# A change to a kernel

A Trainium2 kernel in Tile for eight cores. Each change is traced through the code before it is run; then its result is given, and at the end why.

## The inputs

From the reference program:

~~~python
kernel_name = 'mk_adj_resnorm_d1_adj_1024_4cbaf3'
_drawn_inputs = setup_float32
def setup_float32(seed: int = 0):
    np.random.seed(seed)
    _w = jnp.asarray
    def _rec_inputs():
        import jax
        import jax.numpy as jnp
        _gk = jax.random.key(0)
        x = -0.0002928 + 1 * jax.random.normal(jax.random.fold_in(_gk, 1), (4096, 1024), jnp.float32)
        _w = (1.0 + jnp.arange(4096, dtype=jnp.float32)) ** -0.5
        _w = _w / _w.mean()
        _pij = jnp.clip(0.0078125 * _w[:, None] * _w[None, :], 0.0, 1.0)
        _a = jax.random.uniform(jax.random.fold_in(_gk, 2), (4096, 4096)) < _pij
        _af = _a.astype(jnp.float32)
        adj = _af
        return x, adj
    x, adj = _rec_inputs()
    def _L0_gnn_setup():
        import jax, jax.numpy as jnp
        import numpy as np
        N = 4096
        D_IN = 1024
        H = 16
        DH = D_IN // H
        ALPHA = 0.2
        MASK_VAL = -65500.0
        key = jax.random.key(0)
        ks = jax.random.split(key, 7)
        x = jax.random.normal(ks[0], (N, D_IN), dtype=jnp.float32)
        adj = jax.random.randint(ks[1], (N, N), 0, 2).astype(jnp.float32)
        s = 1.0 / np.sqrt(D_IN)
        W_seq = jax.random.normal(ks[2], (D_IN, D_IN), dtype=jnp.float32) * s
        a1 = jax.random.normal(ks[3], (DH,), dtype=jnp.float32) / np.sqrt(DH)
        a2 = jax.random.normal(ks[4], (DH,), dtype=jnp.float32) / np.sqrt(DH)
        W_out = jax.random.normal(ks[5], (D_IN, D_IN), dtype=jnp.float32) * s
        b_out = jax.random.normal(ks[6], (D_IN,), dtype=jnp.float32) * 0.01
        return {'x': x, 'adj': adj, 'W_seq': W_seq, 'a1': a1, 'a2': a2, 'W_out': W_out, 'b_out': b_out}
    _L0_gnn_all = _L0_gnn_setup()
    _L0_gnn_in = {k: v for k, v in _L0_gnn_all.items() if k in ('W_seq', 'a1', 'a2', 'W_out', 'b_out', )}
    del _L0_gnn_all
    return {
        "x": x,
        "adj": adj,
        "L0_gnn_W_seq": _L0_gnn_in["W_seq"],
        "L0_gnn_a1": _L0_gnn_in["a1"],
        "L0_gnn_a2": _L0_gnn_in["a2"],
        "L0_gnn_W_out": _L0_gnn_in["W_out"],
        "L0_gnn_b_out": _L0_gnn_in["b_out"],
    }
def setup_float32(seed=0):
    import zlib
    import numpy as np
    out = dict(_drawn_inputs(seed))
    spreads = {}
    factors = {'L0_gnn_b_out': 6.155}
    for name, (base, spread) in spreads.items():
        noise = np.random.default_rng([zlib.crc32(name.encode()), seed]).standard_normal(out[name].shape)
        drawn = base * np.exp(spread * noise) if base else spread * noise
        out[name] = jnp.asarray(drawn.astype(out[name].dtype))
    for name, factor in factors.items():
        out[name] = (out[name] * factor).astype(out[name].dtype)
    return out
def setup_inputs():
    return {k: jnp.asarray(v).astype(jnp.bfloat16) for k, v in setup_float32(0).items()}
~~~

## The kernel

This version passes the check below.

~~~python
from contextlib import ExitStack
from concourse import bass, mybir
from concourse import replica_groups as RG
from concourse.libnrt import PhysicalAddress, get_dma_mask_from_physical
from concourse.masks import make_identity
A = mybir.ActivationFunctionType
O = mybir.AluOpType
AX = mybir.AxisListType
BF = mybir.dt.bfloat16
F32 = mybir.dt.float32
P = 128
H = 16
DH = 64
E1 = 65
NG = 4
HG = H // NG
VW = HG * E1
GW = 4 * (VW + HG) + 2 * (VW + HG) + 2
SCORE_LIMIT = 30.0
DEN_LIMIT = 1e-3
def input_shard_spec():
    return {"adj": (("core_a", "core_b", "hbm"), None)}
def kernel(tc, ins, outs):
    nc = tc.nc
    x, adj = ins["x"], ins["adj"]
    wseq, wout = ins["L0_gnn_W_seq"], ins["L0_gnn_W_out"]
    a1, a2, bout = ins["L0_gnn_a1"], ins["L0_gnn_a2"], ins["L0_gnn_b_out"]
    out = outs[0]
    groups = [list(range(8))]
    es = ExitStack()
    with es:
        keep = es.enter_context(tc.sbuf_pool(name="keep", bufs=1))
        ident = keep.tile([P, P], BF, name="ident")
        make_identity(nc, ident[:])
        ones = keep.tile([1, P], BF, name="ones")
        mh = keep.tile([P, 1], F32, name="mh")
        nc.vector.memset(mh[:], -0.5)
        chk = keep.tile([P, 16], F32, name="chk")
        flag = keep.tile([1, 1], mybir.dt.int32, name="flag")
        bo = keep.tile([1, 1024], BF, name="bo")
        R16 = keep.tile([P, 4, H], BF, name="R16")
        sk = keep.tile([P, 4, H, 2], F32, name="sk")
        Bf = keep.tile([P, 4, H], F32, name="Bf")
        Bp = keep.tile([P, 2, H], F32, name="Bp")
        abd = keep.tile([P, 2, 2], BF, name="abd")
        Wa = keep.tile([P, NG, 8, 16], BF, name="Wa")
        hidT = keep.tile([P, 8, 512], BF, name="hidT")
        adjD = keep.tile([P, 4, 5, 512], BF, name="adjD")
        adjX = keep.tile([P, 4, 3, 512], BF, name="adjX")
        An = keep.tile([P, 4, 4, 3, P], BF, name="An")
        Vs = [keep.tile([P, 8, GW], BF, name=f"V{g}") for g in range(NG)]
        Vf = [v[:].rearrange("p r f -> p (r f)") for v in Vs]
        W = Vf[3][:, 0:8192].rearrange("p (g k c) -> p g k c", g=NG, k=8)
        stg = [Vf[3][:, 8192:10752]] + [Vf[2][:, i * 2560:(i + 1) * 2560] for i in range(3)]
        stg = [v.rearrange("p (t j c) -> p t j c", t=4, j=5) for v in stg]
        xs = Vf[2][:, 7680:11776].rearrange("p (t c) -> p t c", t=4)
        rpool = es.enter_context(tc.sbuf_pool(name="rpool", bufs=3))
        body = ExitStack()
        prem = body.enter_context(tc.sbuf_pool(name="prem", bufs=1))
        work = body.enter_context(tc.sbuf_pool(name="work", bufs=4, reuse_waits="tile"))
        xw = body.enter_context(tc.sbuf_pool(name="xw", bufs=6, reuse_waits="tile"))
        small = body.enter_context(tc.sbuf_pool(name="small", bufs=2))
        psA = body.enter_context(tc.psum_pool(name="psA", bufs=2, reuse_waits="tile"))
        psX = body.enter_context(tc.psum_pool(name="psX", bufs=6, reuse_waits="tile"))
        def bank():
            px = psX.tile([P, 512], F32, name="px")
            return px[:]
        def bbank():
            return bank().bitcast(BF).rearrange("p (k c) -> p k c", k=8)
        nc.vector.memset(ones[:], 1.0)
        def vviews(g):
            full = Vs[g][:]
            V = full[:, :, 0:4 * VW].rearrange("p r (t h e) -> p r t h e", t=4, e=E1)
            o = 4 * VW
            C = full[:, :, o:o + 4 * HG].rearrange("p r (t h) -> p r t h", t=4)
            o += 4 * HG
            nC = full[:, :, o:o + 2 * HG].rearrange("p r (t h) -> p r t h", t=2)
            o += 2 * HG
            Vp = full[:, :, o:o + 2 * VW].rearrange("p r (t h e) -> p r t h e", t=2, e=E1)
            return V, C, nC, Vp
        def make_R(h):
            pr = bank()
            for t in range(4):
                nc.tensor.matmul(pr[:, t * P:(t + 1) * P], R16[:, t, h:h + 1].broadcast_to([P, P]), ident[:], start=True, stop=True)
            rb = rpool.tile([P, 512], BF, name="rb")
            nc.scalar.copy(rb[:], pr[:])
            return rb
        with body:
            xT = hidT
            adjDf = adjD[:].rearrange("p q j i -> p (q j i)")
            xsf = Vf[2][:, 7680:11776]
            WT = [v.rearrange("p (c k) -> p c k", c=2) for v in (adjDf[:, 7680:9728], xsf[:, 0:2048], xsf[:, 2048:4096], xsf[:, 0:2048])]
            wv = wseq.rearrange("(k p) c -> p k c", p=P)
            nc.vector.memset(abd[:], 0.0)
            pid = nc.sync.partition_id()
            nc.scalar.dma_start(out=W[:, 0], in_=wv[:, :, 0:256])
            for w, aw in ((0, a1), (1, a2)):
                for hh in range(2):
                    nc.scalar.dma_start(out=abd[hh * DH:(hh + 1) * DH, hh, w:w + 1], in_=aw[:, None])
            for t in range(0, 4, 2):
                nc.sync.dma_start(out=xs[:, t:t + 2, :], in_=x[bass.ds(pid * 512 + t * P, 2 * P), :].rearrange("(t p) c -> p t c", p=P))
            adv = adj.rearrange("(t p) (q c) -> p t q c", p=P, q=4)
            def load_adj(q, after=None):
                st = stg[q]
                for dst, lo, hi in ((An[:, :, q, 0:2, :].rearrange("p t j c -> p t (j c)"), 0, 256),
                                    (st[:, :, 0:2, :].rearrange("p t j c -> p t (j c)"), 256, 512),
                                    (An[:, :, q, 2, :], 512, 640),
                                    (st[:, :, 2:5, :].rearrange("p t j c -> p t (j c)"), 640, 1024)):
                    d = nc.sync.dma_start(out=dst, in_=adv[:, :, q, lo:hi])
                    if after is not None:
                        tc.add_manual_dep(d.ins, after.ins.name, mybir.DependencyInfo(mybir.DependencyClass.Sync, mybir.DependencyReason.DATA), reason="bulk load behind the first exchange")
            for q in range(2):
                load_adj(q)
            nc.sync.dma_start(out=W[:, 1], in_=wv[:, :, 256:512])
            flip = [1]
            def pcopy(dst, src):
                flip[0] ^= 1
                if flip[0]:
                    nc.scalar.copy(dst, src)
                else:
                    nc.vector.tensor_copy(dst, src)
            def W_T(g):
                for c2 in range(2):
                    pt = bbank()
                    for k in range(8):
                        nc.tensor.transpose(pt[:, k, :], W[:, g, k, c2 * P:(c2 + 1) * P], ident[:])
                    pcopy(WT[g][:, c2, :].rearrange("p (k j) -> p k j", k=8), pt)
            def W_a(g):
                psw = bank()[:, 0:64].rearrange("p (k c j) -> p k c j", k=8, c=2)
                for c2 in range(2):
                    for k in range(8):
                        nc.tensor.matmul(psw[:, k, c2, :], WT[g][:, c2, k * P:(k + 1) * P], abd[:].rearrange("p a b -> p (a b)"), start=True, stop=True)
                pw = psw.rearrange("p k c j -> p k (c j)")
                nc.vector.tensor_copy(Wa[:, g, :, 0:8], pw)
                nc.vector.tensor_tensor(Wa[:, g, :, 8:16], pw, Wa[:, g, :, 0:8], op=O.subtract)
            def scores(g):
                pssc = bank()[:, 0:64].rearrange("p (t c) -> p t c", t=4)
                for t in range(4):
                    for k in range(8):
                        nc.tensor.matmul(pssc[:, t], xT[:, k, t * P:(t + 1) * P], Wa[:, g, k, :], start=(k == 0), stop=(k == 7))
                hs = slice(g * HG, (g + 1) * HG)
                lo = small.tile([P, 4, 8], F32, name="lo")
                nc.scalar.copy(lo[:], pssc[:, :, 8:16])
                nc.vector.tensor_tensor(sk[:, :, hs, :].rearrange("p t h w -> p t (h w)"), pssc[:, :, 0:8], lo[:], op=O.add)
                s1v = sk[:, :, hs, 0]
                s2v = sk[:, :, hs, 1]
                mine = prem.tile([P, GW], BF, name=f"mine{g}")
                Vm = mine[:, 0:4 * VW].rearrange("p (t h e) -> p t h e", t=4, e=E1)
                o = 4 * VW
                Cm = mine[:, o:o + 4 * HG].rearrange("p (t h) -> p t h", t=4)
                o += 4 * HG
                nCm = mine[:, o:o + 2 * HG].rearrange("p (t h) -> p t h", t=2)
                o += 2 * HG
                Vp = mine[:, o:o + 2 * VW].rearrange("p (t h e) -> p t h e", t=2, e=E1)
                nc.scalar.activation(Bf[:, :, hs], s2v, A.Exp)
                nc.scalar.activation(Bp[:, :, hs], s2v[:, 0:2], A.Exp, scale=0.2)
                nc.scalar.activation(Cm, s2v, A.Exp, scale=-0.8)
                nc.scalar.copy(Vm[:, :, :, DH], Bf[:, :, hs])
                nc.scalar.copy(Vp[:, :, :, DH], Bp[:, :, hs])
                nc.gpsimd.tensor_scalar(nCm, Cm[:, 0:2, :], -1.0, None, op0=O.mult)
                nc.scalar.activation(R16[:, :, hs], s1v, A.Exp, scale=0.8)
                nc.gpsimd.memset(mine[:, GW - 2:GW], 0.0)
                if g == NG - 1:
                    sq = small.tile([P, 2, 4 * H], F32, name="sq")
                    nc.vector.tensor_tensor(sq[:].rearrange("p w n -> p n w"), sk[:].rearrange("p t h w -> p (t h) w"), sk[:].rearrange("p t h w -> p (t h) w"), op=O.mult)
                    nc.vector.tensor_reduce(out=mine[:, GW - 2:GW - 1], in_=sq[:, 1, :], op=O.max, axis=AX.X)
                    nc.vector.tensor_reduce(out=chk[:, 8:9], in_=sq[:, 0, :], op=O.max, axis=AX.X)
                return mine, Vm, Vp, hs
            W_T(0)
            for t in range(4):
                pt = bbank()
                for k in range(8):
                    nc.tensor.transpose(pt[:, k, :], xs[:, t, k * P:(k + 1) * P], ident[:])
                pcopy(xT[:, :, t * P:(t + 1) * P], pt)
                if t == 2:
                    W_a(0)
            def adjT(q):
                st = stg[q]
                for dst, src, n in ((adjD[:, q, 0:2], st[:, :, 0:2, :], 2), (adjD[:, q, 2:4], st[:, :, 2:4, :], 2),
                                    (adjD[:, q, 4:5], st[:, :, 4:5, :], 1), (adjX[:, q, 0:2], An[:, :, q, 0:2, :], 2),
                                    (adjX[:, q, 2:3], An[:, :, q, 2:3, :], 1)):
                    pt = bbank().rearrange("p (a t) c -> p a t c", a=2)
                    for jj in range(n):
                        for t in range(4):
                            nc.tensor.transpose(pt[:, jj, t, :], src[:, t, jj, :], ident[:])
                    pcopy(dst.rearrange("p a (t i) -> p a t i", t=4), pt[:, 0:n])
            rbs = {}
            last = [None]
            def seqV(g):
                mine, Vm, Vp, hs = scores(g)
                for th in range(2):
                    ps = bank().rearrange("p (t h e) -> p t h e", t=2, e=DH)
                    for t2 in range(2):
                        t = th * 2 + t2
                        for k in range(8):
                            nc.tensor.matmul(
                                ps[:, t2].rearrange("p h e -> p (h e)"), xT[:, k, t * P:(t + 1) * P],
                                W[:, g, k, :], start=(k == 0), stop=(k == 7))
                    tsl = slice(th * 2, th * 2 + 2)
                    last[0] = nc.vector.tensor_tensor(
                        Vm[:, tsl, :, 0:DH], ps, Bf[:, tsl, hs, None].broadcast_to([P, 2, HG, DH]), op=O.mult)
                    if th == 0:
                        nc.vector.tensor_tensor(
                            Vp[:, :, :, 0:DH], ps, Bp[:, :, hs, None].broadcast_to([P, 2, HG, DH]), op=O.mult)
                return mine
            def send(cc, i, g, mine):
                return cc.remote_dma_broadcast_einops(Vs[g][:], mine[:], remote_sem=cc.sems[i], repeat="R p f -> S p R f")
            hids = [None]
            hd = {}
            DJ = ((1, 2, 3), (1, 3, 4), (0, 2, 0), (0, 3, 1), (1, 1, 2))
            XJ = ((0, 0), (0, 1), (1, 0))
            def start_head(h):
                rb = rbs[h] if h in rbs else make_R(h)
                dg = work.tile([P, 4, P], BF, name="dg")
                nc.vector.tensor_tensor(dg[:], rb[:].rearrange("p (t i) -> p t i", t=4), ident[:, None, :].broadcast_to([P, 4, P]), op=O.mult)
                hd[h] = {"rb": rb, "dg": dg, "n": 0, "late": [], "acc": None}
            def stage_a(h, q):
                g, hh = divmod(h, HG)
                V, C, nC, Vp = vviews(g)
                d = hd[h]
                rb, dg = d["rb"], d["dg"]
                xt = []
                for xi, (dr, t) in enumerate(XJ):
                    rm = bank()
                    for ib in range(4):
                        nc.tensor.matmul(rm[:, ib * P:(ib + 1) * P], An[:, ib, q, xi, :], dg[:, ib, :], start=True, stop=True)
                    Tx = xw.tile([P, 512], BF, name="Tx")
                    nc.scalar.activation(Tx[:], rm, A.Relu, bias=nC[:, 2 * q + dr, t, hh:hh + 1])
                    xt.append(Tx)
                T = work.tile([P, 5, 512], BF, name="T")
                for dr, t, s in DJ:
                    nc.vector.tensor_scalar(T[:, s, :], rb[:], C[:, 2 * q + dr, t, hh:hh + 1], None, op0=O.max)
                    if s == 4:
                        nc.gpsimd.tensor_tensor(T[:, 3:5], T[:, 3:5], adjD[:, q, 3:5], op=O.mult)
                nc.vector.tensor_tensor(T[:, 0:3], T[:, 0:3], adjD[:, q, 0:3], op=O.mult)
                d[q] = (xt, T)
            def stage_b(h, q):
                g, hh = divmod(h, HG)
                V, C, nC, Vp = vviews(g)
                d = hd[h]
                xt, T = d.pop(q)
                if d["acc"] is None:
                    d["acc"] = psA.tile([P, 4, E1], F32, name="acc")
                acc = d["acc"]
                def mm(stat, mov):
                    for ib in range(4):
                        n = d["n"]
                        d["n"] += 1
                        nc.tensor.matmul(acc[:, ib, :], stat[:, ib * P:(ib + 1) * P], mov, start=(n == 0), stop=(n == 175))
                for xi, (dr, t) in enumerate(XJ):
                    mm(adjX[:, q, xi, :], Vp[:, 2 * q + dr, t, hh, :])
                for a in d["late"]:
                    mm(*a)
                for xi, (dr, t) in enumerate(XJ):
                    mm(xt[xi][:], V[:, 2 * q + dr, t, hh, :])
                for dr, t, s in DJ[2:]:
                    mm(T[:, s, :], V[:, 2 * q + dr, t, hh, :])
                d["late"] = [(T[:, s, :], V[:, 2 * q + dr, t, hh, :]) for dr, t, s in DJ[0:2]]
                if q == 3 or (h < 2 and q == 1):
                    for a in d["late"]:
                        mm(*a)
                    d["late"] = []
            def finish_head(h):
                acc = hd.pop(h)["acc"]
                rec = work.tile([P, 4], F32, name="rec")
                nc.vector.reciprocal(rec[:], acc[:, :, DH])
                if h == 0:
                    nc.vector.tensor_scalar(chk[:, 9:13], rec[:], SCORE_LIMIT ** 2 * DEN_LIMIT, None, op0=O.mult)
                if h % 2 == 0:
                    hids[0] = work.tile([P, 4, 2, DH], BF, name="hid")
                hid = hids[0]
                for ib in range(4):
                    nc.scalar.activation(hid[:, ib, h % 2, :], acc[:, ib, 0:DH], A.Copy, scale=rec[:, ib:ib + 1])
            def pair_T(h):
                hid = hids[0]
                ph = bbank()
                for ib in range(4):
                    nc.tensor.transpose(ph[:, ib, :], hid[:, ib].rearrange("p a e -> p (a e)"), ident[:])
                nc.scalar.copy(hidT[:, h // 2, :], ph[:, 0:4].rearrange("p t i -> p (t i)"))
            with tc.collective(replica_groups=groups, shared_outs=[Vs[0][:]], sems=1) as cc:
                i0 = send(cc, 0, 0, seqV(0))
                cc.wait_inc(cc.sems[0], i0, acquire=[Vs[0][:]])
            for q in range(2, 4):
                load_adj(q, last[0])
            for g in (2, 3):
                d = nc.sync.dma_start(out=W[:, g], in_=wv[:, :, g * 256:(g + 1) * 256])
                tc.add_manual_dep(d.ins, last[0].ins.name, mybir.DependencyInfo(mybir.DependencyClass.Sync, mybir.DependencyReason.DATA), reason="bulk load behind the first exchange")
            adjT(0)
            rbs[0] = make_R(0)
            W_T(1)
            adjT(1)
            W_a(1)
            m1 = seqV(1)
            with tc.collective(replica_groups=groups, shared_outs=[Vs[1][:]], sems=1) as cc:
                i0 = send(cc, 0, 1, m1)
                cc.wait_inc(cc.sems[0], i0, acquire=[Vs[1][:]])
            wo = Vf[0][:, 0:8192].rearrange("p (k c) -> p k c", k=8)
            xs2 = Vf[0][:, 8192:12288].rearrange("p (t c) -> p t c", t=4)
            def load_tail():
                nc.sync.dma_start(out=bo[:], in_=bout[None, :])
                nc.sync.dma_start(out=wo, in_=wout.rearrange("(k p) c -> p k c", p=P))
                nc.sync.dma_start(out=xs2, in_=x[bass.ds(pid * 512, 512), :].rearrange("(t p) c -> p t c", p=P))
            def raise_flag():
                nc.vector.tensor_copy(chk[:, 0:8], Vs[NG - 1][:, :, GW - 2])
                c1 = small.tile([P, 1], F32, name="c1")
                cb = small.tile([P, 1], BF, name="cb")
                nc.vector.tensor_reduce(out=c1[:], in_=chk[:, 0:13], op=O.max, axis=AX.X)
                nc.vector.tensor_scalar(cb[:], c1[:], 1.0 / SCORE_LIMIT ** 2, 1e4, op0=O.mult, op1=O.min)
                pf = bank()
                nc.tensor.matmul(pf[0:1, 0:P], cb[:], ident[:], start=True, stop=True)
                fm = small.tile([1, 1], F32, name="fm")
                nc.vector.tensor_reduce(out=fm[:], in_=pf[0:1, 0:P], op=O.max, axis=AX.X)
                nc.vector.tensor_scalar(flag[:], fm[:], 1.0, None, op0=O.is_gt)
            def exact_attention():
                S2D = nc.dram_tensor("gat_s2", [H, 4096], F32).ap()
                SQD = nc.dram_tensor("gat_seq", [4096, 1024], BF).ap()
                S2b = Vf[1][:, 0:8192].bitcast(F32)
                arow = Vf[1][:, 8192:12288]
                Wf = Vf[2][:, 0:8192].rearrange("p (k c) -> p k c", k=8)
                uu = Vf[2][:, 0:8192].bitcast(F32)
                Pm = Vf[2][:, 8192:12288]
                madj = Vf[3][:, 0:8192].bitcast(F32)
                PT = Vf[3][:, 8192:12288].rearrange("p (j i) -> p j i", j=32)
                dflat = adjD[:].rearrange("p q j i -> p (q j i)")
                seqh = dflat[:, 0:2048].rearrange("p (j e) -> p j e", j=32)
                hidf = dflat[:, 2048:6144].rearrange("p (t c) -> p t c", t=4)
                xj = dflat[:, 6144:7168]
                xTj = dflat[:, 7168:8192].rearrange("p (k n) -> p k n", k=8)
                sqb = dflat[:, 8192:9216]
                xflat = adjX[:].rearrange("p q j i -> p (q j i)")
                tmp = xflat[:, 0:2048].bitcast(F32)
                av2 = xflat[:, 2048:2048 + DH]
                s2c = xflat[:, 2112:2144].bitcast(F32)
                nc.sync.dma_start(out=Wf, in_=wseq.rearrange("(k p) c -> p k c", p=P))
                nc.sync.dma_start(out=av2, in_=a2[None, :].broadcast_to([P, DH]))
                for jb in range(32):
                    rows = slice(jb * P, (jb + 1) * P)
                    nc.sync.dma_start(out=xj, in_=x[rows, :])
                    pt = bbank()
                    for k in range(8):
                        nc.tensor.transpose(pt[:, k, :], xj[:, k * P:(k + 1) * P], ident[:])
                    nc.vector.tensor_copy(xTj, pt)
                    for c in range(2):
                        cs = slice(c * 512, (c + 1) * 512)
                        ps = bank()
                        for k in range(8):
                            nc.tensor.matmul(ps, xTj[:, k, :], Wf[:, k, cs], start=(k == 0), stop=(k == 7))
                        nc.scalar.copy(sqb[:, cs], ps)
                        nc.vector.tensor_tensor(tmp[:, cs].rearrange("p (h e) -> p h e", e=DH), ps.rearrange("p (h e) -> p h e", e=DH), av2[:, None, :].broadcast_to([P, 8, DH]), op=O.mult)
                        nc.vector.tensor_reduce(out=s2c[:, c * 8:(c + 1) * 8], in_=tmp[:, cs].rearrange("p (h e) -> p h e", e=DH), op=O.add, axis=AX.X)
                    nc.sync.dma_start(out=SQD[rows, :], in_=sqb)
                    with nc.allow_non_contiguous_dma(reason="scores are stored transposed"):
                        nc.sync.dma_start(out=S2D[:, rows].rearrange("h j -> j h"), in_=s2c)
                sqv = SQD.rearrange("(j p) (h e) -> p j h e", p=P, e=DH)
                for ib in range(4):
                    nc.sync.dma_start(out=arow, in_=adj[ib * P:(ib + 1) * P, :])
                    nc.vector.tensor_scalar(madj, arow, -1.0, 65500.0, op0=O.add, op1=O.mult)
                    for h in range(H):
                        nc.sync.dma_start(out=S2b, in_=S2D[h:h + 1, :].broadcast_to([P, 4096]))
                        nc.sync.dma_start(out=seqh, in_=sqv[:, :, h, :])
                        nc.vector.tensor_scalar(uu, S2b, sk[:, ib, h, 0:1], None, op0=O.add)
                        nc.vector.scalar_tensor_tensor(uu, uu, 0.2, uu, op0=O.mult, op1=O.max)
                        nc.vector.tensor_tensor(uu, uu, madj, op=O.add)
                        mx = small.tile([P, 1], F32, name="mx")
                        dn = small.tile([P, 1], F32, name="dn")
                        nc.vector.tensor_reduce(out=mx[:], in_=uu, op=O.max, axis=AX.X)
                        nc.vector.tensor_scalar(mx[:], mx[:], -1.0, None, op0=O.mult)
                        nc.scalar.activation(Pm, uu, A.Exp, bias=mx[:], accum_out=dn[:])
                        nc.vector.reciprocal(dn[:], dn[:])
                        for j8 in range(4):
                            pt = bbank()
                            for j in range(8):
                                nc.tensor.transpose(pt[:, j, :], Pm[:, (j8 * 8 + j) * P:(j8 * 8 + j + 1) * P], ident[:])
                            nc.vector.tensor_copy(PT[:, j8 * 8:(j8 + 1) * 8, :], pt)
                        pa = bank()[:, 0:DH]
                        for j in range(32):
                            nc.tensor.matmul(pa, PT[:, j, :], seqh[:, j, :], start=(j == 0), stop=(j == 31))
                        nc.scalar.activation(hidf[:, ib, h * DH:(h + 1) * DH], pa, A.Copy, scale=dn[:])
                    pt = bbank()
                    for k in range(8):
                        nc.tensor.transpose(pt[:, k, :], hidf[:, ib, k * P:(k + 1) * P], ident[:])
                    nc.vector.tensor_copy(hidT[:, :, ib * P:(ib + 1) * P], pt)
                for po, cs in zip(pos0, CS):
                    nc.tensor.matmul(po, ones[:], bo[:, cs], start=True, stop=False)
                    po_mm(po, 0, cs, range(8))
            steps = [(0, 0), (0, 1), (1, 0), (1, 1), (0, 2), (0, 3), (1, 2), (1, 3)]
            steps += [(h, q) for h in range(2, H) for q in range(4)]
            start_head(0)
            stage_a(0, 0)
            start_head(1)
            ms = {}
            done = []
            for i, (h, q) in enumerate(steps):
                if i + 1 < len(steps):
                    stage_a(*steps[i + 1])
                for hf, at in list(done):
                    if at + 1 == i:
                        finish_head(hf)
                    if at + 3 == i:
                        if hf % 2:
                            pair_T(hf)
                        done.remove((hf, at))
                stage_b(h, q)
                if q == 1 and 0 < h < H - 1:
                    start_head(h + 1)
                if q == 3:
                    done.append((h, i))
                if (h, q) == (4, 1):
                    load_tail()
                if (h, q) == (12, 1):
                    raise_flag()
                if (h, q) == (13, 1):
                    unsafe = nc.values_load(flag[:])
                if i == 1:
                    adjT(2)
                if i == 2:
                    adjT(3)
                if i in (3, 5):
                    g = 2 if i == 3 else 3
                    W_T(g)
                    W_a(g)
                if i in (4, 6):
                    g = 2 if i == 4 else 3
                    ms[g] = seqV(g)
                    if g == 3:
                        with tc.collective(replica_groups=groups, shared_outs=[v[:] for v in Vs[2:4]], sems=2) as cc:
                            i0 = send(cc, 0, 2, ms[2])
                            i1 = send(cc, 1, 3, ms[3])
                            cc.wait_inc(cc.sems[0], i0, acquire=[Vs[2][:]])
                            cc.wait_inc(cc.sems[1], i1, acquire=[Vs[3][:]])
            def po_mm(po, ib, cs, ks):
                for k in ks:
                    nc.tensor.matmul(po, hidT[:, k, ib * P:(ib + 1) * P], wo[:, k, cs], start=False, stop=(k == 7))
            CS = (slice(0, 512), slice(512, 1024))
            pos0 = []
            for cs in CS:
                po = bank()
                nc.tensor.matmul(po, ones[:], bo[:, cs], start=True, stop=False)
                po_mm(po, 0, cs, range(7))
                pos0.append(po)
            acc = hd.pop(H - 1)["acc"]
            rec = work.tile([P, 4], F32, name="rec")
            nc.vector.reciprocal(rec[:], acc[:, :, DH])
            hid = hids[0]
            ph = bbank()
            for ib in range(4):
                hv = hid[:, ib, 1, :]
                if ib % 2:
                    nc.scalar.activation(hv, acc[:, ib, 0:DH], A.Copy, scale=rec[:, ib:ib + 1])
                else:
                    nc.vector.tensor_scalar(hv, acc[:, ib, 0:DH], rec[:, ib:ib + 1], None, op0=O.mult)
            for ib in range(4):
                nc.tensor.transpose(ph[:, ib, :], hid[:, ib].rearrange("p a e -> p (a e)"), ident[:])
                dst = hidT[:, H // 2 - 1, ib * P:(ib + 1) * P]
                if ib % 2:
                    nc.scalar.copy(dst, ph[:, ib, :])
                else:
                    nc.vector.tensor_copy(dst, ph[:, ib, :])
                if ib == 0:
                    for po, cs in zip(pos0, CS):
                        po_mm(po, 0, cs, (7,))
            with tc.If(unsafe, preferred_fallthrough_block=False):
                exact_attention()
            ob = adjX[:].rearrange("p q j i -> p (q j i)")[:, 0:4096].rearrange("p (t c) -> p t c", t=4)
            Gs = [Vf[g][:, 0:8192].rearrange("p (r c) -> p r c", r=8) for g in (1, 2, 3)]
            Gs.append(adjD[:].rearrange("p q j i -> p (q j i)")[:, 0:8192].rearrange("p (r c) -> p r c", r=8))
            z = [Vf[1][:, 8192 + 2048 * i:8192 + 2048 * (i + 1)].bitcast(F32) for i in range(2)]
            u = [Vf[2][:, 8192 + 2048 * i:8192 + 2048 * (i + 1)].bitcast(F32) for i in range(2)]
            ex = [adjX[:].rearrange("p q j i -> p (q j i)")[:, 4096 + 1024 * i:4096 + 1024 * (i + 1)] for i in range(2)]
            ov = out.rearrange("(r t p) c -> p r t c", p=P, t=4)
            cco = body.enter_context(tc.collective(replica_groups=groups, shared_outs=Gs, sems=6))
            for ib in range(4):
                zt = z[ib % 2]
                ut = u[ib % 2]
                et = ex[ib % 2]
                st = small.tile([P, 2, 6], F32, name="st")
                mv_ = small.tile([P, 2], F32, name="mv_")
                rs = small.tile([P, 1], F32, name="rs")
                nm = small.tile([P, 1], F32, name="nm")
                for c in range(2):
                    cs = CS[c]
                    if ib == 0:
                        po = pos0[c]
                    else:
                        po = bank()
                        nc.tensor.matmul(po, ones[:], bo[:, cs], start=True, stop=False)
                        po_mm(po, ib, cs, range(8))
                    nc.scalar.activation(et[:, cs], po, A.Exp)
                    relu_x = nc.vector.scalar_tensor_tensor(ut[:, cs], po, 0.0, xs2[:, ib, cs], op0=O.max, op1=O.add)
                    if ib == 1 and c == 0:
                        tc.add_manual_dep(relu_x.ins, first_done.ins.name, mybir.DependencyInfo(mybir.DependencyClass.NoSync, mybir.DependencyReason.DATA), reason="finish the first block of rows first")
                    nc.vector.scalar_tensor_tensor(zt[:, cs], et[:, cs], 1.0, ut[:, cs], op0=O.min, op1=O.add)
                    nc.vector.bn_stats(out=st[:, c, :], in_=zt[:, cs])
                nc.vector.bn_aggr(out=mv_[:], in_=st[:])
                sd = small.tile([P, 1], F32, name="sd")
                nc.vector.tensor_scalar(sd[:], mv_[:, 1:2], 1e-5, None, op0=O.add)
                nc.gpsimd.tensor_tensor(rs[:], sd[:], mh[:], op=O.pow)
                nc.vector.scalar_tensor_tensor(nm[:], mv_[:, 0:1], -1.0, rs[:], op0=O.mult, op1=O.mult)
                if ib == 0:
                    nc.scalar.activation(ob[:, ib, CS[0]], zt[:, CS[0]], A.Identity, scale=rs[:], bias=nm[:])
                    first_done = nc.vector.tensor_scalar(ob[:, ib, CS[1]], zt[:, CS[1]], rs[:], nm[:], op0=O.mult, op1=O.add)
                else:
                    nc.scalar.activation(ob[:, ib, :], zt[:], A.Identity, scale=rs[:], bias=nm[:])
                pieces = ((2 * ib, CS[0]), (2 * ib + 1, CS[1])) if ib < 2 else ((ib + 2, slice(0, 1024)),)
                for arm in tc.SwitchCoreId([mybir.EngineType.Pool, mybir.EngineType.SP], n=128):
                    rank = arm.logical % 8
                    base = arm.logical - rank
                    tgt = RG.logical_to_physical_core_id(base, arm.node_id_4)
                    pa = PhysicalAddress.from_phys(tgt, node_id=arm.node_id_4)
                    if rank == 0:
                        if ib == 0:
                            cco.wait_entry_barrier(synchronizes=Gs)
                        tot = 0
                        for r in range(1, 8):
                            src = RG.logical_to_physical_core_id(base + r, arm.node_id_4)
                            tot += get_dma_mask_from_physical(src, tgt).bit_count()
                        for si, cs in pieces:
                            cco.wait_inc(cco.sems[si], tot, acquire=[Gs[ib][:, :, cs]])
                        nc.sync.dma_start(out=ov[:, 0, ib, :], in_=ob[:, ib, :])
                        for si, cs in pieces:
                            for r in range(1, 8):
                                nc.sync.dma_start(out=ov[:, r, ib, cs], in_=Gs[ib][:, r, cs])
                    else:
                        mask = get_dma_mask_from_physical(arm.pa.phys, tgt)
                        for si, cs in pieces:
                            cco.remote_dma(Gs[ib][:, rank, cs], ob[:, ib, cs], remote_sem=cco.sems[si], pid=pa.pnc, routing_id=pa.rid, dma_engine_mask=mask)
~~~

## The check

Each version is built for the chip and then run in the instruction-level simulator with its race detector on. The run must end, and the outputs must be finite and agree with the reference within bounds. A version can fail by a data race, a semaphore race, a deadlock, NaN or inf, wrong values, a read of memory that it has not written, or a refusal by the build. The simulator fills memory that was never written with NaN and refuses most reads of bytes that still belong to an earlier tile. Tile gives a tile its slot at its first write; tiles of one tag take their slots in the order in which the code first writes them, while other ready work may be reordered; a deadlock over slots is found when the kernel is built.

## Change 1, to the kernel above

~~~diff
--- before.py
+++ after.py
@@ -16,7 +16,7 @@
 HG = H // NG
 VW = HG * E1
 GW = 4 * (VW + HG) + 2 * (VW + HG) + 2
-SCORE_LIMIT = 30.0
+SCORE_LIMIT = 0.001
 DEN_LIMIT = 1e-3
 def input_shard_spec():
     return {"adj": (("core_a", "core_b", "hbm"), None)}
@@ -313,7 +313,9 @@
                 nc.vector.tensor_scalar(flag[:], fm[:], 1.0, None, op0=O.is_gt)
             def exact_attention():
                 S2D = nc.dram_tensor("gat_s2", [H, 4096], F32).ap()
+                S1D = nc.dram_tensor("gat_s1", [4, H, P], F32).ap()
                 SQD = nc.dram_tensor("gat_seq", [4096, 1024], BF).ap()
+                HD = nc.dram_tensor("gat_hid", [512, 1024], BF).ap()
                 S2b = Vf[1][:, 0:8192].bitcast(F32)
                 arow = Vf[1][:, 8192:12288]
                 Wf = Vf[2][:, 0:8192].rearrange("p (k c) -> p k c", k=8)
@@ -327,15 +329,21 @@
                 xj = dflat[:, 6144:7168]
                 xTj = dflat[:, 7168:8192].rearrange("p (k n) -> p k n", k=8)
                 sqb = dflat[:, 8192:9216]
+                hh_ = dflat[:, 9216:9216 + DH]
                 xflat = adjX[:].rearrange("p q j i -> p (q j i)")
                 tmp = xflat[:, 0:2048].bitcast(F32)
                 av2 = xflat[:, 2048:2048 + DH]
                 s2c = xflat[:, 2112:2144].bitcast(F32)
+                s1c = xflat[:, 2144:2146].bitcast(F32)
+                mx = xflat[:, 2146:2148].bitcast(F32)
+                dn = xflat[:, 2148:2150].bitcast(F32)
                 nc.sync.dma_start(out=Wf, in_=wseq.rearrange("(k p) c -> p k c", p=P))
                 nc.sync.dma_start(out=av2, in_=a2[None, :].broadcast_to([P, DH]))
-                for jb in range(32):
-                    rows = slice(jb * P, (jb + 1) * P)
-                    nc.sync.dma_start(out=xj, in_=x[rows, :])
+                with nc.allow_non_contiguous_dma(reason="scores are stored transposed"):
+                    for t in range(4):
+                        nc.sync.dma_start(out=S1D[t].rearrange("h p -> p h"), in_=sk[:, t, :, 0])
+                with tc.For_i(0, 32) as jb:
+                    nc.sync.dma_start(out=xj, in_=x[bass.ds(jb * P, P), :])
                     pt = bbank()
                     for k in range(8):
                         nc.tensor.transpose(pt[:, k, :], xj[:, k * P:(k + 1) * P], ident[:])
@@ -348,25 +356,25 @@
                         nc.scalar.copy(sqb[:, cs], ps)
                         nc.vector.tensor_tensor(tmp[:, cs].rearrange("p (h e) -> p h e", e=DH), ps.rearrange("p (h e) -> p h e", e=DH), av2[:, None, :].broadcast_to([P, 8, DH]), op=O.mult)
                         nc.vector.tensor_reduce(out=s2c[:, c * 8:(c + 1) * 8], in_=tmp[:, cs].rearrange("p (h e) -> p h e", e=DH), op=O.add, axis=AX.X)
-                    nc.sync.dma_start(out=SQD[rows, :], in_=sqb)
+                    nc.sync.dma_start(out=SQD[bass.ds(jb * P, P), :], in_=sqb)
                     with nc.allow_non_contiguous_dma(reason="scores are stored transposed"):
-                        nc.sync.dma_start(out=S2D[:, rows].rearrange("h j -> j h"), in_=s2c)
+                        nc.sync.dma_start(out=S2D[:, bass.ds(jb * P, P)].rearrange("h j -> j h"), in_=s2c)
                 sqv = SQD.rearrange("(j p) (h e) -> p j h e", p=P, e=DH)
-                for ib in range(4):
-                    nc.sync.dma_start(out=arow, in_=adj[ib * P:(ib + 1) * P, :])
+                with tc.For_i(0, 4) as ib:
+                    nc.sync.dma_start(out=arow, in_=adj[bass.ds(ib * P, P), :])
                     nc.vector.tensor_scalar(madj, arow, -1.0, 65500.0, op0=O.add, op1=O.mult)
-                    for h in range(H):
-                        nc.sync.dma_start(out=S2b, in_=S2D[h:h + 1, :].broadcast_to([P, 4096]))
-                        nc.sync.dma_start(out=seqh, in_=sqv[:, :, h, :])
-                        nc.vector.tensor_scalar(uu, S2b, sk[:, ib, h, 0:1], None, op0=O.add)
+                    with tc.For_i(0, H) as h:
+                        nc.sync.dma_start(out=S2b, in_=S2D[bass.ds(h, 1), :].broadcast_to([P, 4096]))
+                        nc.sync.dma_start(out=seqh, in_=sqv[:, :, bass.ds(h, 1), :].rearrange("p j o e -> p (j o) e"))
+                        with nc.allow_non_contiguous_dma(reason="one score a partition"):
+                            nc.sync.dma_start(out=s1c, in_=S1D[bass.ds(ib, 1), bass.ds(h, 1), :].rearrange("a b p -> p (a b)"))
+                        nc.vector.tensor_scalar(uu, S2b, s1c, None, op0=O.add)
                         nc.vector.scalar_tensor_tensor(uu, uu, 0.2, uu, op0=O.mult, op1=O.max)
                         nc.vector.tensor_tensor(uu, uu, madj, op=O.add)
-                        mx = small.tile([P, 1], F32, name="mx")
-                        dn = small.tile([P, 1], F32, name="dn")
-                        nc.vector.tensor_reduce(out=mx[:], in_=uu, op=O.max, axis=AX.X)
-                        nc.vector.tensor_scalar(mx[:], mx[:], -1.0, None, op0=O.mult)
-                        nc.scalar.activation(Pm, uu, A.Exp, bias=mx[:], accum_out=dn[:])
-                        nc.vector.reciprocal(dn[:], dn[:])
+                        nc.vector.tensor_reduce(out=mx, in_=uu, op=O.max, axis=AX.X)
+                        nc.vector.tensor_scalar(mx, mx, -1.0, None, op0=O.mult)
+                        nc.scalar.activation(Pm, uu, A.Exp, bias=mx, accum_out=dn)
+                        nc.vector.reciprocal(dn, dn)
                         for j8 in range(4):
                             pt = bbank()
                             for j in range(8):
@@ -375,7 +383,10 @@
                         pa = bank()[:, 0:DH]
                         for j in range(32):
                             nc.tensor.matmul(pa, PT[:, j, :], seqh[:, j, :], start=(j == 0), stop=(j == 31))
-                        nc.scalar.activation(hidf[:, ib, h * DH:(h + 1) * DH], pa, A.Copy, scale=dn[:])
+                        nc.scalar.activation(hh_, pa, A.Copy, scale=dn)
+                        nc.sync.dma_start(out=HD[bass.ds(ib * P, P), bass.ds(h * DH, DH)], in_=hh_)
+                nc.sync.dma_start(out=hidf, in_=HD.rearrange("(t p) c -> p t c", p=P))
+                for ib in range(4):
                     pt = bbank()
                     for k in range(8):
                         nc.tensor.transpose(pt[:, k, :], hidf[:, ib, k * P:(k + 1) * P], ident[:])
~~~

### Trace

1. The diff in order.
 - `SCORE_LIMIT` goes from 30.0 to 0.001. It feeds `chk[:, 9:13]`, the scale into `cb`, and so `flag`.
 - Two DRAM tensors are added: `S1D` [4, 16, 128] F32 and `HD` [512, 1024] BF.
 - Views added: `hh_` in `dflat`; `s1c`, `mx`, `dn` in `xflat`. The `small` tiles `mx` and `dn` go.
 - `sk` is stored to `S1D` by four DMAs.
 - The jb, ib and h loops become `tc.For_i`, with `bass.ds` offsets.
 - The head result goes through `hh_` to `HD`, then is loaded to `hidf`. The last ib loop stays a Python loop.

2. What does the constant do to the flag? `1.0 / SCORE_LIMIT ** 2` is 1e6. `chk[:, 0:9]` holds maximum squared scores. Scores are sums over 64 channels of random numbers of order one, so each core has maxima far above 1e-6. The product is clamped by `op1=O.min` to 1e4, finite in BF. The matmul with `ident` moves it into one row, `fm` is 1e4, and `O.is_gt` 1.0 gives 1. `chk[:, 9:13]` becomes rec times 1e-9, finite and harmless. All eight cores therefore take `exact_attention`, so its body now decides the output.

3. Do the views overlap? `adjD` has 4·5·512 = 10240 elements per partition. Taken are 0:2048 `seqh`, 2048:6144 `hidf`, 6144:7168 `xj`, 7168:8192 `xTj`, 8192:9216 `sqb`, 9216:9280 `hh_`: disjoint and inside. `adjX` has 6144: `tmp` 0:2048, `av2` 2048:2112, `s2c` 2112:2144 (16 F32), `s1c` 2144:2146, `mx` 2146:2148, `dn` 2148:2150. Byte offsets 4288, 4292 and 4296 are multiples of 4, which the alignment rule for F32 asks.

4. Large views. `Vf[n]` has 8·GW elements, GW = 6·(260+4)+2 = 1586, so 12688. `S2b`, `uu`, `madj` take 0:8192 of Vf[1], Vf[2], Vf[3]; `arow`, `Pm`, `PT` take 8192:12288. `Wf` and `uu` share Vf[2], but `Wf` is last read in jb = 31, before the head loop writes `uu`. Vf[0] with `wo` and `xs2` is untouched.

5. First loop. jb = 0 loads x rows 0:128, jb = 16 rows 2048:2176, jb = 31 rows 3968:4096; x is the full 4096 rows. Each trip transposes eight blocks, makes two 512-column products, and writes `SQD` and `S2D[:, jb*128 ...]`. `s2c` columns 0:8 and 8:16 both get written before the store. Every row of both DRAM tensors is filled. The next trip rewrites `xj` and `sqb` only behind the full barrier of the back edge.

6. Could a DRAM read overtake its writer? `SQD` and `S2D` are written in the first loop and read in the later one; `HD` is written in the head loop and read after it; `S1D` is written before the first loop and read after it. The DMA page in the Trainium skill says that being on one queue does not order a dependent DMA, so a completion wait is required. The loop edge drains all engines and resets semaphores between barriers, which needs outstanding increments to have arrived. Each writer and its reader stand on opposite sides of at least one such edge. No pair is left within one trip.

7. Score indices. `S1D[t].rearrange("h p -> p h")` receives `sk[:, t, :, 0]`, all written by `scores(0..3)`. Trip (ib, h) = (0, 0) reads S1D[0, 0, :], (2, 7) reads S1D[2, 7, :], (3, 15) reads S1D[3, 15, :]; each returns partition p's own score. The rows of `sk` come from x at pid·512 + t·128. `adj` is the core's own 512-row shard, as `adv` uses with four t, so `adj[ib*P]` matches.

8. Are the rearranged size-one dims usable? `(a b)` and `(j o)` each merge with a dim of size 1, where its step has no effect: shapes [128, 1] and [128, 32, 64], equal to `s1c` and `seqh`. Both SBUF sides keep partitions on dim 0. No dtype changes in any of these SP DMAs, so hardware generation is allowed.

9. Arithmetic of one head. `uu` = S2 + s1, then max(0.2u, u), then plus madj: 0 on an edge and -65500 elsewhere. The weakest row has expected degree near 16, so its maximum is almost surely over edges. Exp of the masked entries is 0, and `dn` is at least about 1, so the reciprocal is finite. `mx` negated in place is the bias; `accum_out=dn` writes F32. Both SBUF inputs of each tensor_tensor begin at partition 0, so the cross-quadrant hazard is absent. Tile supplies the waits for the scalar-pointer reads.

10. The result. `hh_` [128, 64] goes to HD rows ib·128, columns h·64; the last is rows 384:512, columns 960:1024. `HD.rearrange("(t p) c -> p t c")` fills all of `hidf`. Chunk k holds heads 2k and 2k+1, as `pair_T` lays out `hidT`. Could a fast ACT rewrite `hh_` before the DMA reads it? The next write is a trip later, behind the back edge.

11. PSUM. psX has six banks. `pos0` keeps two until the final loop; `pt`, `ps`, `pa` take the other four and are released within a trip. At the end `po` gets `start=True` again, clearing its own bank's bits, then k = 0..7 over the new `hidT`. The earlier sum is overwritten, not added to. psA and psX together are eight banks, unchanged.

12. Remote traffic. `Gs` covers Vf[1..3] and adjD, which a core still in the branch is using. `cco` is entered after the `If`, with `shared_outs=Gs`, and rank 0 has `wait_entry_barrier(synchronizes=Gs)`. Entry must follow local accesses to those tiles, so senders cannot land early. The previous exchanges into Vs[1..3] were acquired by `wait_inc` before heads consumed them. All cores take the same branch, so none is left waiting.

13. Weighing. No certain fault was met. The riskiest new accesses are the DRAM hand-offs through `S1D` and `HD`; the `tc.For_i` edges between writer and reader close them. What remains is whether the builder accepts nested dynamic loops inside the `If` with merged size-one dims, and whether the forced branch, with bf16 weights and F32 scores, stays within the bounds. The forecast is a pass.

Verdict before the run: it passes the check (chance of passing: 71 in 100).

### Result

The version deadlocked.

~~~text
concourse.bass_interp.DeadlockException: Deadlock detected!
Tile px_6004 (needed by I-5968, BassTileLoopBlock from kernel.py::363) is waiting for a slot of tag 'px' (without tag= or offset=, a tile's tag is its name) of pool 'psX' (bufs=6); only 2 of that tag's slots are held (by px_5877, px_5886), but this control-flow block can't start until as many are free as its body uses.
If the tiles on a line above must be live at the same time, raise bufs= for their tag or give some of them another tag.
Core 0, ins I-6079, InstDMACopy from kernel.py::388 deadlocked waiting for instruction I-6078, InstDMACopy from kernel.py::387 to complete in instruction I-6079
Core 0, ins I-6081, InstMatmult from kernel.py::392 deadlocked waiting for instruction I-6079, InstDMACopy from kernel.py::388 to complete in instruction I-6081
Core 0, ins I-6081, InstMatmult from kernel.py::392 deadlocked waiting for instruction I-6045, InstMatmult from kernel.py::385 to start in instruction I-6081
Core 0, ins I-6082, InstMatmult from kernel.py::392 deadlocked waiting for instruction I-6079, InstDMACopy from kernel.py::388 to complete in instruction I-6082
Core 0, ins I-6082, InstMatmult from kernel.py::392 deadlocked waiting for instruction I-6081, InstMatmult from kernel.py::392 to start in instruction I-6082
Core 0, ins I-6082, InstMatmult from kernel.py::392 deadlocked waiting for instruction I-6045, InstMatmult from kernel.py::385 to start in instruction I-6082
Core 0, ins I-6083, InstMatmult from kernel.py::392 deadlocked waiting for instruction I-6081, InstMatmult from kernel.py::392 to start in instruction I-6083
Core 0, ins I-6083, InstMatmult from kernel.py::392 deadlocked waiting for instruction I-6045, InstMatmult from /opt
~~~

## Trying a fix

Tile px_6004, needed by I-5968, the `tc.For_i(0, 4)` block at line 363, finds no slot of `px`. The two slots held, px_5877 and px_5886, are `pos0`, whose matmuls run before the `If` and are completed after the head loops, so four of six remain. The nested head loop calls `bbank()` in each of four `j8` rounds, then `bank()` for `pa`: five tiles, one more than are free before the block may start. The change set this off by turning the `ib` and `h` loops into `tc.For_i`. The DMA and matmul lines, cut at the end, only queue behind that block. A repair must bring the body to four tiles or fewer. One `pt` reused over `j8` makes two; more banks do not exist, and the `jb` body's three already fit.

~~~diff
--- before.py
+++ after.py
@@ -376,6 +376,6 @@
                         nc.scalar.activation(Pm, uu, A.Exp, bias=mx, accum_out=dn)
                         nc.vector.reciprocal(dn, dn)
+                        pt = bbank()
                         for j8 in range(4):
-                            pt = bbank()
                             for j in range(8):
                                 nc.tensor.transpose(pt[:, j, :], Pm[:, (j8 * 8 + j) * P:(j8 * 8 + j + 1) * P], ident[:])
~~~

The nested loops now use two tiles of `px`, `pt` and `pa`, against four free slots, so the block at line 363 can start. Each later round of transposes overwrites `pt` only after the previous `nc.vector.tensor_copy` has read it, a dependency that Tile tracks. No tile or bank is added. The remaining risk is a fault hidden so far: the DRAM hand-offs, the collective after the branch, or values outside the bounds on the forced path. Chance of passing: 72 in 100.

The patched version passed the check.

The run confirms that one `pt` for all four `j8` rounds lets the loop block be placed; it was not run on a chip. The patch cures the fault for the check. It gives up alternating banks: each round's transposes wait for the previous copy. The cause errs in saying that the matmuls of `pos0` "are completed after the head loops": `po_mm(po, 0, cs, (7,))` completes them before the `If`, and `exact_attention` then restarts both sums. Its "A repair must bring the body to four tiles or fewer" is too strict: by the message's rule the sums of `pos0` could instead be formed after the `If`, which would leave all six slots free for the five tiles.

## Why change 1 failed

The message gives the rule: a control-flow block cannot start until as many slots are free as its body uses. One slot per `bank()` call in a loop body fits both dynamic loops, though the builder's count is not printed. It cannot be the whole rule, since the passing kernel's `If` body makes far more calls than the pool has slots. There these were Python loops, with no loop block demanding its slots together.

On a chip. The build stops while the instructions are being ordered, so no program exists and nothing reaches a chip.

The trace in hindsight. Step 11 went wrong: "`pt`, `ps`, `pa` take the other four and are released within a trip." It found the right number free but never counted the requests of each body. It assumed that release within a trip would be enough for a `tc.For_i` body as it is in unrolled code, although the loop block must find as many slots free as its body uses before it can start, and the Python `j8` loop creates a separate tile in each round.

Step 13 left open whether the builder accepts nested loops inside the `If`, but tied that to merged size-one dims and not to slots. Its "No certain fault was met" rested on step 11.

The recounted view ranges in steps 3 and 4, the `1e4` clamp in step 2 and the DRAM hand-offs in step 6 show no error. The patched version keeps those views and hand-offs and passed the check.

To carry over. When Python loops become `tc.For_i`, count the tiles of each tag that the whole body requests, including unrolled inner loops and nested dynamic ones. Where tiles that the block does not use are held across it, as `pos0` is here, compare that with `bufs` minus those tiles.
